# A change to a kernel

A Trainium2 kernel in raw Bass. Each change is traced through the code before it is run; then its result is given, and at the end why.

## The kernel

This version passes the check below. Parts that the changes do not touch are left out, as marked.

~~~python
from contextlib import ExitStack
import numpy as np
import concourse.bass as bass
from concourse import mybir
F32 = mybir.dt.float32
F32R = mybir.dt.float32r
I32 = mybir.dt.int32
U32 = mybir.dt.uint32
ALU = mybir.AluOpType
ACT = mybir.ActivationFunctionType
AX_X = mybir.AxisListType.X
P = 128
D = 256
KD = D // P
BATCH, SEQ = 4, 512
T = BATCH * SEQ
BLK = 512
NBLK = T // BLK
NT = T // P
HT = NT // 2
HEAD = 16
# ... lines 22 to 36 left out
FILLS = SLOTS // (P * FILL_ROWS)
SCATTERS = HT * TOPK0
FILL_DEPTH, SCATTER_DEPTH = 2, 4
W_EARLY = 13
W_CHUNKS = ((0, W_EARLY), (W_EARLY, 19), (19, 26), (26, E0))
W_PIECES = (1, 6, 7, 6)
EXPERT_BYTES = KD * 2 * F0 * 4
NB1 = HT * TOPK1 + E1 - 1
SLOTS1 = NB1 * P
SCATTERS1 = HT * TOPK1
CH = 32
NCH = SEQ // CH
GLA_SCALE = float(HEAD) ** -0.5
QUARTERS = 4
C_ID, C_HEADS, C_CAUSAL, C_NEGL, C_START = 0, P, 2 * P, 3 * P, 4 * P
C_TRI = C_START + SEQ
C_EPS = C_TRI + G1 * G1
C_HSEL = C_EPS + 1
C_THR = C_HSEL + NH
C_PIDX = C_THR + HT
C_ALL = C_PIDX + 1
V_BQ, V_GW, V_ROUTE0 = 0, 2, 4
V_ROUTE1 = V_ROUTE0 + KD * E0
V_ALL = V_ROUTE1 + KD * E1
R_BKV, R_BO, R_EB = 0, 2 * D, 3 * D
R_ALL = R_EB + E0
KVW = P + 2
SW = P + NH
STD_AT, WIDTH_AT, LOGITS_AT, ROUTE_AT = 0, 2, 6, 7
PLACE_AT = ROUTE_AT + 6
TABLE_AT = PLACE_AT + 2
KQ_AT, DECAY_AT, CHUNKS_AT = 0, 2, 8
MEAN_AT = CHUNKS_AT + NCH
OUT_AT = MEAN_AT + NBLK + 1
LAST_STEP = OUT_AT + 4 * NBLK
class Block:
    def __init__(self, layer, half, b, routed):
        self.layer, self.half, self.b, self.routed = layer, half, b, routed
        self.tile, self.part = HT * half + b // 2, b % 2
        self.g = self.n = self.before = self.added = 0
BLOCKS = [Block(0, _h, _b, True) for _h in range(2) for _b in range(NB)]
BLOCKS += [Block(1, 0, _b, False) for _b in range(2 * HT)] + [Block(1, 0, _b, True) for _b in range(NB1)]
BLOCKS += [Block(1, 1, _b, False) for _b in range(HT)] + [Block(1, 1, _b, True) for _b in range(NB1)]
BLOCKS += [Block(1, 1, _b, False) for _b in range(HT, 2 * HT)]
ROUTED = []
_added = 0
for _g, _k in enumerate(BLOCKS):
    _k.g, _k.n, _k.before, _k.added = _g, len(ROUTED), len(ROUTED), _added
    if _k.routed:
        ROUTED.append(_k)
    elif _k.part == 1:
        _added += 1
ALL_BLOCKS = len(BLOCKS)
LAYER0_BLOCKS = 2 * NB
SHARED1 = 2 * HT
GATHERS = 2 * SCATTERS + 2 * SCATTERS1
PREP_AT = (NB + 9 + SCATTERS * 4 // 5, LAYER0_BLOCKS + 3 + (SCATTERS - 1) * 2 // 5 + 1)
COMBINE_AT = {}
for _n in range(SCATTERS):
    COMBINE_AT.setdefault(NB + 8 + _n * 4 // 5, []).append(_n)
    COMBINE_AT.setdefault(LAYER0_BLOCKS + 3 + _n * 2 // 5, []).append(SCATTERS + _n)
for _n in range(SCATTERS1):
    COMBINE_AT.setdefault(PREP_AT[1] + TABLE_AT + 8 + _n * 2 // 3, []).append(2 * SCATTERS + _n)
    COMBINE_AT.setdefault(ALL_BLOCKS - HT + 3 + _n * 2 // 5, []).append(2 * SCATTERS + SCATTERS1 + _n)
RECUR_AT = PREP_AT[1] + LOGITS_AT + 2
END_AT = max(RECUR_AT + LAST_STEP, max(COMBINE_AT) + 1)
SLOT_SUMS_AT = (2, 9)
EXPERT_ROW_AT = (12, 14)
def needed(n):
    return n > 0
def build(nc, x_nat, w_attn, sh_gu, sh_dn, wgu0, wdn0, wgu1, wdn1, sh_gu1, sh_dn1, vecs, rows, consts, w_gla, out):
    with ExitStack() as ctx:
        def sem(name):
            return ctx.enter_context(nc.semaphore(name))
        def f(ap):
            return ap.bitcast(F32)
        banks = ctx.enter_context(nc.psum_tensor("banks", [P, 8, BLK], F32))
        bank = [banks[:, i, :] for i in range(8)]
        def region(start, limit):
            cursor = [start]
            def at(name, shape, dt=F32):
                size = 4
                for n in shape[1:]:
                    size *= n
                t = nc.alloc_sbuf_tensor_at(name, shape, dt, offset=cursor[0])
                cursor[0] += -(-size // 32) * 32
                assert cursor[0] <= limit, (name, cursor[0], limit)
                return t
            return at
        BASE, END = 4224, 229368 // 32 * 32
        XN_AT = BASE
        ACC_AT = XN_AT + 16384
        TOK_AT = ACC_AT + 16384
# ... lines 130 to 137 left out
        acc = main("acc", [P, NT, D])
# ... lines 139 to 186 left out
        w0 = early("w0", [P, KD, 4 * D])
# ... lines 188 to 196 left out
        at_ = early("a_turned", [P, KD, BLK])
# ... lines 198 to 224 left out
        kq = late("kq", [P, KD, 2, BATCH, P])
        q_bd = late("q_bd", [P, NCH, BATCH, CH])
        k_bd = late("k_bd", [P, NCH, BATCH, CH])
        e_bd = late("e_bd", [P, NCH, BATCH, CH])
# ... lines 229 to 231 left out
        x_chunk = late("x_chunk", [P, 2, KD, BATCH, CH])
# ... lines 233 to 240 left out
        w1_raw = free("w1_raw", [P, KD, 2 * HEAD + 2 * D])
        shw1 = free("shw1", [P, 2, KD, 2 * F0])
# ... lines 243 to 260 left out
        gla_in = sem("gla_in")
        wgu1_in = sem("wgu1_in")
        shared1_in = sem("shared1_in")
# ... lines 264 to 292 left out
        kv_biased = sem("kv_biased")
# ... lines 294 to 297 left out
        q_biased = sem("q_biased")
# ... lines 299 to 307 left out
        projected = sem("projected")
        attn_added = sem("attn_added")
# ... lines 310 to 362 left out
        block = ctx.enter_context(nc.Block())
# ... lines 364 to 370 left out
        def _(sp):
            def tokens_in(c):
                sp.dma_start(acc[:, 4 * c:4 * c + 4, :], x_nat[blk(c), :].rearrange("(j p) d -> p j d", p=P))\
                    .then_inc(x_in[c], 16)
            def fill(h):
                rows_ = xg[h].rearrange("(n p r) d -> n p (r d)", p=P, r=FILL_ROWS)
                for n in range(FILLS * h, FILLS * (h + 1)):
                    s = n % FILL_DEPTH
                    if n >= FILL_DEPTH:
                        sp.wait_ge(fill_in[s], 16 * (n // FILL_DEPTH))
                    sp.dma_start(rows_[n - FILLS * h], zeros[:]).then_inc(fill_in[s], 16)
            def experts_in(first, last, c):
                sp.dma_start(wgu[:, first:last], wgu0[:, first:last]).then_inc(w_in[c], 16)
            tokens_in(0)
            sp.dma_start(cst[:], consts).then_inc(const_in, 16)
            tokens_in(1)
            sp.dma_start(vec[:], vecs).then_inc(rows_in, 16)
            sp.dma_start(row[:], rows.partition_broadcast(P)).then_inc(rows_in, 16)
            sp.dma_start(shw[:], sh_gu).then_inc(shared_in, 16)
            tokens_in(2)
            tokens_in(3)
            sp.dma_start(shd[:], sh_dn).then_inc(shared_in, 16)
            sp.wait_ge(zeros_made, 1)
            fill(0)
            sp.dma_start(w0[:], w_attn).then_inc(w0_in, 16)
            experts_in(0, W_EARLY, 0)
            fill(1)
            for h in range(2):
                for first in range(0, NB1, FILL_ROWS):
                    r = min(FILL_ROWS, NB1 - first)
                    sp.dma_start(xg1[h][first * P:(first + r) * P, :].rearrange("(p r) d -> p (r d)", r=r),
                                 zeros[:, 0:r * D]).then_inc(fill1_in, 16)
            def block_rows(k):
                x, y = (xg, xg1)[k.layer], k.n % XB_RING
                if k.b == 0 and k.layer == 0:
                    for s in range(SCATTER_DEPTH):
                        sp.wait_ge(scat_in[s], 16 * of_ring(SCATTERS * (k.half + 1), s, SCATTER_DEPTH))
                elif k.b == 0:
                    sp.wait_ge(scat1_in[k.half], 16 * SCATTERS1)
                if k.n >= XB_RING:
                    sp.wait_ge(x_tp, k.n - XB_RING + 1)
                sp.dma_start(xb[:, y, :], x[k.half][k.b * P:(k.b + 1) * P, :]).then_inc(xb_in[y], 16)
            def down_weights(k):
                s = k.n % WD_RING
                src = (wdn0, wdn1)[k.layer]
                if k.layer == 0:
                    e = sp.value_load(table[0:1, k.half, k.b:k.b + 1], min_val=0, max_val=E0 - 1)
                else:
                    if k.b == 0:
                        sp.wait_ge(table1_done, k.half + 1)
                    e = sp.value_load(table1[0:1, k.half, k.b:k.b + 1], min_val=0, max_val=E1 - 1)
                if k.n >= WD_RING:
                    sp.wait_ge(d_mm, ROUTED[k.n - WD_RING].g + 1)
                sp.dma_start(wd[:, s].rearrange("p a n -> p (a n)"),
                             src[bass.ds(e, 1), :, :].rearrange("a p n -> p (a n)")).then_inc(wd_in[s], 16)
            def block_out(k):
                y = (yg, yg1)[k.layer][k.half]
                sp.wait_ge(y_done, k.n + 1)
                sp.dma_start(y[k.b * P:(k.b + 1) * P, :], yb[:, k.n % YB_RING, :]).then_inc(y_st[k.n % YB_RING], 16)
            sp.wait_ge(sh_dn_mm, NT)
            sp.wait_ge(slots_done, 2)
            sp.wait_ge(table_done, 2)
            for k in BLOCKS[0:4]:
                block_rows(k)
            for k in BLOCKS[0:2]:
                down_weights(k)
            sp.wait_ge(attn_added, NT)
            sp.wait_ge(wk_done, 2)
            for g in range(ALL_BLOCKS + 1):
                if g >= 1 and BLOCKS[g - 1].routed:
                    block_out(BLOCKS[g - 1])
                if g + 2 < ALL_BLOCKS and BLOCKS[g + 2].routed:
                    down_weights(BLOCKS[g + 2])
                if g + 4 < ALL_BLOCKS and BLOCKS[g + 4].routed:
                    block_rows(BLOCKS[g + 4])
# ... lines 446 to 455 stand in the diff
                    sp.dma_start(wgu_1[:, e:e + E1 // 2], wgu1[:, e:e + E1 // 2]).then_inc(wgu1_in, 16)
            for c in range(NBLK):
                sp.wait_ge(y_turned, 2 * c + 2)
                sp.wait_ge(combined, GATHERS if c >= 2 else GATHERS - SCATTERS1)
                sp.dma_start(out[blk(c), :].rearrange("(j p) d -> p j d", p=P), acc[:, 4 * c:4 * c + 4, :])\
                    .then_inc(stored, 16)
            sp.wait_ge(stored, 16 * NBLK)
        @block.gpsimd
        def _(pool):
            v = nc.gpsimd
            v.memset(zeros[:], 0.0).then_inc(zeros_made, 1)
            v.memset(mean_w[:], 1.0 / D)
            v.memset(ones[:], 1.0)
            v.memset(over[:], 1.0)
            v.memset(reset[:], 1.0).then_inc(pool_chain, 1)
            pool.wait_ge(pool_chain, 1)
            v.memset(reset[:, :, 0:1], 0.0).then_inc(const_made, 1)
            v.memset(reset1[:], 1.0).then_inc(pool_chain, 1)
            pool.wait_ge(pool_chain, 2)
            v.memset(reset1[:, :, 0:1], 0.0)
            v.memset(kv[:, :, :, :, P:KVW], 1.0).then_inc(const_made, 1)
            pool.wait_ge(rows_in, 32)
            for c in range(NBLK):
                pool.wait_ge(nat_normed, c + 1)
                x = acc[:, 4 * c:4 * c + 4, :]
                v.tensor_tensor(x, x, row[:, R_BO:R_BO + D].unsqueeze(1).to_broadcast([P, 4, D]), ALU.add)\
                    .then_inc(bo_added, 1)
            def rows_out(h):
# ... lines 484 to 486 left out
                for i in range(SCATTERS):
# ... lines 488 to 494 left out
                    elif i < SCATTERS // 2:
                        pool.wait_ge(sh_dn_mm, 5 + i // 3)
                    else:
                        pool.wait_ge(kv_mm, 1 + (i - SCATTERS // 2) // 2)
                    pool.indirect_dma_start(xg[h], bass.IndirectOffsetOnAxis(ap=slot_idx[:, t, k:k + 1], axis=0),
                                            tok[:, t, :], None).then_inc(scat_in[s], 16)
            def outputs_in(layer, h):
                per, y = (TOPK0, TOPK1)[layer], (yg, yg1)[layer][h]
                idx = (slot_idx, slot_idx1)[layer]
                done = NB * (h + 1) if layer == 0 else LAYER0_BLOCKS + NB1 * (h + 1)
                for s in range(YB_RING):
                    pool.wait_ge(y_st[s], 16 * of_ring(done, s, YB_RING))
                for i in range(HT * per):
                    n = HT * per * h + i + 2 * SCATTERS * layer
                    t, k = HT * h + i // per, i % per
                    if n >= YK_RING:
                        pool.wait_ge(combined, n - YK_RING + 1)
                    pool.indirect_dma_start(yk[:, n % YK_RING, :], None, y,
                                            bass.IndirectOffsetOnAxis(ap=idx[:, t, k:k + 1], axis=0))\
                        .then_inc(yk_in[n % YK_RING], 16)
            def rows_out1(h):
                pool.wait_ge(slots1_done, h + 1)
                pool.wait_ge(fill1_in, 16 * 2 * -(-NB1 // FILL_ROWS))
                for t in range(HT * h, HT * h + HT):
                    for k in range(TOPK1):
                        if h == 0:
                            pool.wait_ge(gu_mm, PREP_AT[0] + PLACE_AT + 3 + TOPK1 * t + k)
                        pool.indirect_dma_start(xg1[h], bass.IndirectOffsetOnAxis(ap=slot_idx1[:, t, k:k + 1], axis=0),
                                                tok[:, t, :], None).then_inc(scat1_in[h], 16)
            rows_out(0)
            rows_out(1)
            outputs_in(0, 0)
# ... lines 527 to 533 stand in the diff
            v.memset(kq[:], 0.0).then_inc(pool_chain, 1)
            pool.wait_ge(pool_chain, 3)
            raw = w1_raw[:, :, 0:2 * HEAD].rearrange("p k (w h) -> p k w h", w=2)
            for b in range(BATCH):
                v.tensor_copy(kq[:, :, :, b, 32 * b:32 * b + HEAD], raw).then_inc(kq_made, 1)
            rows_out1(1)
            outputs_in(1, 0)
            outputs_in(1, 1)
        @block.tensor
        def _(pe):
            eye = cst[:, C_ID:C_ID + P]
            everything = slice(None)
            def to_width(c, k):
                pe.wait_ge(nat_normed, c + 1)
                if c >= 1:
                    pe.wait_ge(normed, 2 * c + k - 1)
                for j in range(4):
                    mm = pe.transpose(bank[6 + k][:, j * P:(j + 1) * P],
                                      tok[:, 4 * c + j, k * P:(k + 1) * P], eye)
                mm.then_inc(width_tp, 1)
            def logits0(h):
                pe.wait_ge(rows_in, 32)
                pe.wait_ge(normed, 4 * h + 4)
                for t in range(HT):
                    for k in range(KD):
                        mm = pe.matmul(bank[7][:, t * E0:(t + 1) * E0],
# ... lines 560 to 613 left out
                    to_width(c, k)
            logits0(0)
            shared_gate(0)
            shared_up(0)
            for t in range(NT):
                if t + 1 < NT:
                    shared_gate(t + 1)
                shared_turn(t)
                if t + 1 < NT:
                    shared_up(t + 1)
                shared_down(t)
                if t == 0:
                    pe.wait_ge(score_done, 1)
                    for c in range(2, NBLK):
                        for k in range(KD):
                            to_width(c, k)
                    logits0(1)
                if t in SLOT_SUMS_AT:
                    slot_sums(SLOT_SUMS_AT.index(t))
                if t in EXPERT_ROW_AT:
                    expert_row(EXPERT_ROW_AT.index(t))
            def kv_product(t):
                b, j = divmod(t, 4)
                if t == 0:
                    pe.wait_ge(w0_in, 16)
# ... lines 639 to 646 stand in the diff
                mm.then_inc(kv_mm, 1)
# ... lines 648 to 653 stand in the diff
                mm.then_inc(q_mm, 1)
            def state_product(b, hb):
                pe.wait_ge(kv_full, b + 1)
                if b >= 1:
                    pe.wait_ge(state_masked, 2 * b)
                for j in range(4):
                    mm = pe.matmul(bank[4][:, hb * KVW:hb * KVW + P + 1], kv[:, b % 2, j, hb, 0:P],
                                   kv[:, b % 2, j, 2 + hb, 0:P + 1], start=j == 0, stop=j == 3,
                                   skip_group_check=True)
                mm.then_inc(state_mm, 1)
            def ratio_product(t):
                b, j = divmod(t, 4)
                pe.wait_ge(state_masked, 2 * b + 2)
                pe.wait_ge(q_full, b + 1)
                if t >= 1:
                    pe.wait_ge(attn_nat, t)
                else:
                    pe.wait_ge(sh_added, NT)
                for hb in range(2):
                    mm = pe.matmul(bank[5][:, hb * SW:(hb + 1) * SW], qf[:, b % 2, hb, j * P:(j + 1) * P],
                                   state[:, hb, :], start=True, stop=True, skip_group_check=True)
                mm.then_inc(ratio_mm, 1)
            def attn_turn(b, k):
                pe.wait_ge(attn_nat, 4 * b + 4)
                if b >= 1:
                    pe.wait_ge(attn_turned, 2 * (b - 1) + k + 1)
                elif k == 0:
                    pe.wait_ge(table_done, 2)
                for j in range(4):
                    mm = pe.transpose(bank[6 + k][:, j * P:(j + 1) * P], a_nat[:, j, k * P:(k + 1) * P], eye)
                mm.then_inc(attn_tp, 1)
            def out_product(t):
# ... lines 686 to 696 stand in the diff
                pe.wait_ge(xb_in[k.n % XB_RING], 16 * (k.n // XB_RING + 1))
                if k.n >= 1:
                    pe.wait_ge(xt_done, k.n)
                for c in range(KD):
                    mm = pe.transpose(bank[4][:, c * P:(c + 1) * P], xb[:, k.n % XB_RING, c * P:(c + 1) * P], eye)
                mm.then_inc(x_tp, 1)
            expert = [None, None]
            def block_expert(k):
                if k.layer == 0:
                    expert[k.g % 2] = pe.value_load(table[0:1, k.half, k.b:k.b + 1], min_val=0, max_val=E0 - 1)
                elif k.routed:
                    if k.b == 0:
                        pe.wait_ge(table1_done, k.half + 1)
                    expert[k.g % 2] = pe.value_load(table1[0:1, k.half, k.b:k.b + 1], min_val=0, max_val=E1 - 1)
            def block_up(k, c):
# ... lines 712 to 717 stand in the diff
                    if c == 0:
                        for part, (first, _) in enumerate(W_CHUNKS):
                            if k.g == first:
                                pe.wait_ge(w_in[part], 16 * W_PIECES[part])
                    rows_ = xt[:, k.n % 2, c, :]
                    weights = wgu[:, bass.ds(expert[k.g % 2], 1), c, :].rearrange("p a n -> p (a n)")
                elif k.routed:
                    if c == 0 and k.b == 0:
                        pe.wait_ge(wgu1_in, 32)
                    rows_ = xt[:, k.n % 2, c, :]
# ... lines 728 to 734 stand in the diff
                mm = pe.matmul(bank[2 + k.g % 2][:, 0:2 * F0], rows_, weights,
                               start=c == 0, stop=c == 1, skip_group_check=True)
                if c == 1:
                    mm.then_inc(gu_mm, 1)
            def block_hidden_turn(k):
                pe.wait_ge(hid_done, k.g + 1)
                if k.g >= 1:
                    pe.wait_ge(ht_done, k.g)
                for c in range(2):
                    mm = pe.transpose(bank[6][0:FH, c * P:(c + 1) * P], hb_[:, k.g % 2, c * FH:(c + 1) * FH], eye)
                mm.then_inc(ht_tp, 1)
            def block_down(k):
                pe.wait_ge(ht_done, k.g + 1)
                start = k.routed or k.part == 0
                if k.routed:
                    pe.wait_ge(wd_in[k.n % WD_RING], 16 * (k.n // WD_RING + 1))
                if start and k.before:
                    pe.wait_ge(y_done, k.before)
                if start and k.added:
                    pe.wait_ge(sh1_added, k.added)
                for c in range(2):
                    weights = wd[:, k.n % WD_RING, c, :] if k.routed else shd1[:, k.part, c, :]
                    mm = pe.matmul(bank[7][:, 0:D], ht[:, k.g % 2, c, :], weights, start=start and c == 0,
                                   stop=c == 1 and (k.routed or k.part == 1), skip_group_check=True)
                mm.then_inc(d_mm, 1)
            for b in range(BATCH + 1):
                if b < BATCH:
                    kv_product(4 * b)
                    kv_product(4 * b + 1)
                for j in range(4):
                    if b < BATCH and j < 2:
# ... lines 766 to 768 left out
                if b < BATCH:
# ... lines 770 to 774 left out
                if b < BATCH:
# ... lines 776 to 781 left out
            def prepare(h, n, end):
# ... lines 783 to 797 left out
                elif n == LOGITS_AT:
# ... lines 799 to 806 left out
                elif n == PLACE_AT:
# ... lines 808 to 814 left out
                elif n == TABLE_AT:
                    pe.wait_ge(expert1_done, h + 1)
                    pe.matmul(side[0:1, 2 * P:2 * P + NB1], e_col1[:, h, :], cst[:, C_ID:C_ID + NB1],
                              start=True, stop=True, skip_group_check=True).then_inc(table1_mm, 1)
            def recurrence_product(w):
                pe.wait_ge(normed1, 2 * QUARTERS)
                pe.wait_ge(kq_made, BATCH)
                for b in range(BATCH):
# ... lines 823 to 862 left out
            def gate_product(c, m):
# ... lines 864 to 868 left out
                for k in range(KD):
                    pe.matmul(bank[m][:], w1_raw[:, k, 2 * HEAD + D + m * P:2 * HEAD + D + (m + 1) * P],
                              xn[:, k, blk(c)], start=k == 0, stop=False, skip_group_check=True)
                for k in range(KD):
                    mm = pe.matmul(bank[m][:], w1_raw[:, k, 2 * HEAD + m * P:2 * HEAD + (m + 1) * P],
# ... lines 874 to 886 left out
            def recur(n, end):
# ... lines 888 to 890 left out
                elif KQ_AT <= n < KQ_AT + 2:
                    recurrence_product(n - KQ_AT)
                elif CHUNKS_AT <= n < MEAN_AT:
                    chunk_front(n - CHUNKS_AT)
                elif MEAN_AT <= n < MEAN_AT + NBLK:
                    mean_square(n - MEAN_AT)
                elif OUT_AT <= n < LAST_STEP:
                    c, part = divmod(n - OUT_AT, 4)
                    if part < 2:
                        gate_product(c, part)
                    else:
                        output_turn(c, part - 2)
# ... lines 903 to 906 left out
            block_turn(BLOCKS[0])
            block_turn(BLOCKS[1])
            block_expert(BLOCKS[0])
            block_expert(BLOCKS[1])
            block_up(BLOCKS[0], 0)
            block_up(BLOCKS[0], 1)
            for g in range(END_AT):
                nxt = BLOCKS[g + 1] if g + 1 < ALL_BLOCKS else None
                if nxt:
                    block_up(nxt, 0)
                if g < ALL_BLOCKS:
                    block_hidden_turn(BLOCKS[g])
                if nxt:
                    block_up(nxt, 1)
                if g + 2 < ALL_BLOCKS:
                    block_expert(BLOCKS[g + 2])
                if g + 2 < ALL_BLOCKS and BLOCKS[g + 2].routed:
                    block_turn(BLOCKS[g + 2])
                steps(g, 0)
                if g < ALL_BLOCKS:
                    block_down(BLOCKS[g])
                steps(g, 1)
        @block.scalar
        def _(act):
# ... lines 931 to 975 left out
            def query_bias(b, m):
# ... lines 977 to 980 left out
                v.activation(qf[:, b % 2, m, :], bank[2 + m], ACT.Identity, bias=vec[:, V_BQ + m:V_BQ + m + 1])\
                    .then_inc(q_biased, 1)
# ... lines 983 to 986 left out
            def attn_out(b, k):
# ... lines 988 to 990 left out
                v.copy(at_[:, k, :], bank[6 + k]).then_inc(attn_turned, 1)
            for b in range(BATCH + 1):
                if b < BATCH:
# ... lines 994 to 1015 left out
            def prepare(h, n, end):
# ... lines 1017 to 1022 left out
                elif WIDTH_AT <= n < LOGITS_AT:
# ... lines 1024 to 1027 left out
                elif n == ROUTE_AT:
# ... lines 1029 to 1036 left out
            def o_out(i):
                act.wait_ge(o_mm, i + 1)
                for m in range(KD):
                    cp = v.copy(o_t[:, m, :].rearrange("p (b c s) -> p c b s", b=BATCH, s=CH)[:, i],
                                bank[1][:, m * P:(m + 1) * P].rearrange("p (b s) -> p b s", b=BATCH))
# ... lines 1042 to 1047 left out
            def recur(n, end):
# ... lines 1049 to 1053 left out
                elif n == KQ_AT:
                    act.wait_ge(gla_kq_mm, 1)
                    v.activation(rec_q[:], bank[0][:], ACT.Silu).then_inc(gla_act, 1)
                elif n == KQ_AT + 1:
# ... lines 1058 to 1061 left out
                elif CHUNKS_AT <= n < MEAN_AT:
                    chunk_act(n - CHUNKS_AT)
                elif n == MEAN_AT + NBLK:
                    act.wait_ge(ms_mm, NBLK)
                    v.activation(rms[:], bank[0][:, 0:NT], ACT.Sqrt, bias=eps).then_inc(rms_std, 1)
                elif OUT_AT <= n < LAST_STEP and (n - OUT_AT) % 4 < 2:
# ... lines 1068 to 1076 left out
            block_turned(BLOCKS[0])
            block_turned(BLOCKS[1])
            block_silu(BLOCKS[0])
            for g in range(END_AT):
                if g + 1 < ALL_BLOCKS:
                    block_silu(BLOCKS[g + 1])
                if g + 2 < ALL_BLOCKS and BLOCKS[g + 2].routed:
                    block_turned(BLOCKS[g + 2])
                steps(g, 0)
                if g < ALL_BLOCKS and BLOCKS[g].routed:
                    block_result(BLOCKS[g])
                steps(g, 1)
        @block.vector
        def _(dve):
# ... lines 1091 to 1096 left out
            def stats(tiles):
                for t in tiles:
                    last = v.bn_stats(bn[:, t, :], acc[:, t, :])
# ... lines 1100 to 1103 left out
            def normalise(t, out):
                return v.tensor_scalar(out, acc[:, t, :], mean_var[:, t, 0:1], rstd[:, t:t + 1],
# ... lines 1106 to 1115 left out
            def route0(h, piece):
# ... lines 1117 to 1120 left out
                if piece == 0:
                    dve.wait_ge(score_done, h + 1)
                    eb = row[:, R_EB:R_EB + E0].unsqueeze(1).to_broadcast([P, HT, E0])
                    link(v.tensor_tensor(pk, scr, eb, ALU.add))
# ... lines 1125 to 1133 left out
                    link(v.tensor_tensor(gr, one, two, ALU.add))
                elif piece == 1:
# ... lines 1136 to 1142 left out
                elif piece == 2:
# ... lines 1144 to 1147 left out
                elif piece == 3:
# ... lines 1149 to 1151 left out
                elif piece == 4:
# ... lines 1153 to 1155 left out
                elif piece == 5:
                    link(v.tensor_tensor(rp, chosen, scr, ALU.mult))
                    link(v.tensor_reduce(total[:, :, 0], rp, AX_X, ALU.add))
                elif piece == 6:
                    link(v.tensor_scalar(total, total, 1e-20, None, ALU.add))
# ... lines 1161 to 1163 left out
            def choose(h):
# ... lines 1165 to 1171 left out
                v.tensor_tensor_scan(upto[:].rearrange("p e t -> p (e t)"), reset[:].rearrange("p e t -> p (e t)"),
                                     mask[:, h].rearrange("p e t -> p (e t)"), 0.0, ALU.mult, ALU.add)\
                    .then_inc(upto_done, 1)
            def place(h):
# ... lines 1176 to 1181 left out
                link(v.tensor_reduce(nb, over[:], AX_X, ALU.add))
                link(v.tensor_tensor_scan(end, ones[:, 0:E0], nb, 0.0, ALU.mult, ALU.add))
                link(v.tensor_tensor(base, end, nb, ALU.subtract))
                link(v.tensor_scalar(base, base, float(P), 1.0, ALU.mult, ALU.add))
                link(v.tensor_tensor(slot[:, h], bank[7][:, 0:D].rearrange("p (t e) -> p t e", e=E0),
                                     base.unsqueeze(1).to_broadcast([P, HT, E0]), ALU.add))
# ... lines 1188 to 1191 left out
                v.tensor_scalar(slot_idx[:, tiles], top_slot[:, tiles], -1.0, None, ALU.add).then_inc(slots_done, 1)
            def block_experts(h):
                link(v.tensor_scalar(is_end[:, h], ends[:, h], cst[:, C_PIDX:C_PIDX + 1], None, ALU.is_le))
                link(v.tensor_reduce(e_col[:, h], is_end[:, h], AX_X, ALU.add))
# ... lines 1196 to 1199 left out
            def slot_weights(h):
# ... lines 1201 to 1205 left out
                ins = v.tensor_reduce(wk[:, tiles], wk_eq[:], AX_X, ALU.add)
# ... lines 1207 to 1232 left out
            def shared_add(t):
                dve.wait_ge(sh_dn_mm, t + 1)
                dve.wait_ge(bo_added, t // 4 + 1)
                v.tensor_tensor(acc[:, t, :], bank[5 + t % 2][:, 0:D], acc[:, t, :], ALU.add)\
# ... lines 1237 to 1254 left out
            def kv_bias(t):
# ... lines 1256 to 1259 left out
                v.tensor_tensor(kv[:, b % 2, j, :, 0:P], bank[j % 2].rearrange("p (g n) -> p g n", n=P),
                                row[:, R_BKV:R_BKV + 2 * D].rearrange("p (g n) -> p g n", n=P), ALU.add)\
                    .then_inc(kv_biased, 1)
                dve.wait_ge(kv_biased, t + 1)
                v.tensor_scalar(kvx[:, j, :].rearrange("p (g n) -> p g n", n=P), kv[:, b % 2, j, 0:2, 0:P],
                                0.0, None, ALU.min).then_inc(kv_min, 1)
            def query_min(b, m):
                u = 2 * b + m
                dve.wait_ge(q_biased, u + 1)
                v.tensor_scalar(qx[:, m, :], qf[:, b % 2, m, :], 0.0, None, ALU.min).then_inc(q_min, 1)
            def elu_plus_one(values, exps):
                return v.scalar_tensor_tensor(out=values, in0=values, scalar=0.0, in1=exps,
                                              op0=ALU.max, op1=ALU.add)
            def keys_full(b):
                dve.wait_ge(kv_exped, b + 1)
                for g in range(2):
                    last = elu_plus_one(kv[:, b % 2, :, g, 0:P], kvx[:, :, g * P:(g + 1) * P])
                last.then_inc(kv_full, 1)
            def queries_full(b):
                dve.wait_ge(q_exped, b + 1)
                elu_plus_one(qf[:, b % 2], qx[:]).then_inc(q_full, 1)
            def mask_state(b, hb):
                dve.wait_ge(state_mm, 2 * b + 2)
                if b >= 1:
                    dve.wait_ge(ratio_mm, 4 * b)
                own_ = bank[4][:, hb * KVW:hb * KVW + P + 1]
                v.tensor_tensor(state[:, hb, 0:P], own_[:, 0:P], cst[:, C_HEADS:C_HEADS + P], ALU.mult)
                v.tensor_scalar(state[:, hb, P:SW], cst[:, C_HSEL:C_HSEL + NH], own_[:, P:P + 1], None,
                                ALU.mult).then_inc(state_masked, 1)
            def ratio(t):
                both = bank[5][:, 0:2 * SW].rearrange("p (a n) -> p a n", a=2)
                dve.wait_ge(ratio_mm, t + 1)
                link(v.tensor_scalar(inv[:], both[:, :, P:SW], TINY, None, ALU.add))
                link(v.reciprocal(inv[:], inv[:]))
                if t >= 4:
                    dve.wait_ge(attn_tp, t // 4 * 2)
                v.tensor_tensor(a_nat[:, t % 4].rearrange("p (a h e) -> p a h e", a=2, h=NH),
                                both[:, :, 0:P].rearrange("p a (h e) -> p a h e", h=NH),
# ... lines 1298 to 1304 stand in the diff
                    kv_bias(4 * b + 1)
                for j in range(4):
                    if b < BATCH and j < 2:
                        kv_bias(4 * b + 2 + j)
                    if b >= 1:
                        ratio(4 * (b - 1) + j)
                if b < BATCH:
                    query_min(b, 0)
                    query_min(b, 1)
                    keys_full(b)
                    queries_full(b)
                    mask_state(b, 0)
                    mask_state(b, 1)
                if b >= 1:
                    for j in range(4):
                        attn_add(4 * (b - 1) + j)
                if b < 2:
                    slot_weights(b)
            def block_hidden_turned(k):
                dve.wait_ge(ht_tp, k.g + 1)
                if k.g >= 2:
                    dve.wait_ge(d_mm, k.g - 1)
                v.tensor_copy(ht[:, k.g % 2].rearrange("p c n -> p (c n)"), bank[6][0:FH, 0:D]).then_inc(ht_done, 1)
            def block_hidden(k):
                dve.wait_ge(sg_done, k.g + 1)
                if k.g >= 2:
# ... lines 1331 to 1333 left out
            def block_shared(k):
                dve.wait_ge(d_mm, k.g + 1)
                v.tensor_tensor(acc[:, k.tile, :], bank[7][:, 0:D], acc[:, k.tile, :], ALU.add).then_inc(sh1_added, 1)
            def combine(n):
                layer = int(n >= 2 * SCATTERS)
                t, k = divmod(n - 2 * SCATTERS * layer, (TOPK0, TOPK1)[layer])
# ... lines 1340 to 1342 left out
                v.scalar_tensor_tensor(out=acc[:, t, :], in0=yk[:, n % YK_RING, :],
                                       scalar=(wk, wk1)[layer][:, t, k:k + 1], in1=acc[:, t, :],
                                       op0=ALU.mult, op1=ALU.add).then_inc(combined, 1)
# ... lines 1346 to 1351 left out
                return tuple(wide1[:, a, 0:HT * n * n].rearrange("p (t a b) -> p t a b", t=HT, a=n) for a in range(2))
            def group_order(gr):
                a, b = wide(G1)
                mine = gr.unsqueeze(3).to_broadcast([P, HT, G1, G1])
                other = gr.unsqueeze(2).to_broadcast([P, HT, G1, G1])
                tri = cst[:, C_TRI:C_TRI + G1 * G1].rearrange("p (a b) -> p a b", b=G1).unsqueeze(1)\
                    .to_broadcast([P, HT, G1, G1])
                v.tensor_tensor(a, other, mine, ALU.is_gt)
                link(v.tensor_tensor(b, other, mine, ALU.is_equal))
                link(v.tensor_tensor(b, b, tri, ALU.mult))
                link(v.tensor_tensor(a, a, b, ALU.add))
            def route1(h, n):
                tiles = slice(HT * h, HT * h + HT)
                w8, ex, total, masked = score1[:, tiles], pick1[:, tiles], tot1[:, tiles], rep1[:, tiles]
                two = ex.rearrange("p t (g e) -> p t g e", g=G1)
                gr, best, rest = group1[:, tiles], top1[:, tiles], rank1[:, tiles]
                if n == LOGITS_AT:
                    dve.wait_ge(logits1_done, h + 1)
                    link(v.tensor_copy(w8, bank[5][:, 0:HT * E1].rearrange("p (t e) -> p t e", e=E1)))
                    link(v.tensor_reduce(total[:, :, 0], w8, AX_X, ALU.max))
                    v.tensor_tensor(w8, w8, total.to_broadcast([P, HT, E1]), ALU.subtract).then_inc(score1_done, 1)
                elif n == ROUTE_AT:
                    dve.wait_ge(softmax_exp, h + 1)
                    link(v.tensor_reduce(total[:, :, 0], ex, AX_X, ALU.add))
                    link(v.reciprocal(total, total))
                    link(v.tensor_tensor(ex, ex, total.to_broadcast([P, HT, E1]), ALU.mult))
                    link(v.tensor_tensor(gr, two[:, :, :, 0], two[:, :, :, 1], ALU.max))
                elif n == ROUTE_AT + 1:
                    group_order(gr)
                elif n == ROUTE_AT + 2:
                    link(v.tensor_reduce(rest[:, :, 0:G1], wide(G1)[0], AX_X, ALU.add))
                    link(v.tensor_scalar(gr, rest[:, :, 0:G1], float(TOPG1), None, ALU.is_lt))
                    link(v.tensor_tensor(masked.rearrange("p t (g e) -> p t g e", g=G1), two,
                                         gr.unsqueeze(3).to_broadcast([P, HT, G1, E1 // G1]), ALU.mult))
                elif n == ROUTE_AT + 3:
                    for t in range(HT):
                        last = v.max(best[:, t, :], masked[:, t, :])
                    link(last)
                    link(v.memset(best[:, :, TOPK1:8], 3e38))
                elif n == ROUTE_AT + 4:
                    for t in range(HT):
                        last = v.match_replace(rest[:, t, :], best[:, t, :], masked[:, t, :], -3e38)
                    link(last)
                elif n == ROUTE_AT + 5:
                    chosen = mask1[:].rearrange("p e t -> p t e")
                    if h:
                        dve.wait_ge(slot1_mm, h)
                    link(v.tensor_tensor(chosen, rest, masked, ALU.not_equal))
                    v.tensor_tensor_scan(upto1[:].rearrange("p e t -> p (e t)"),
                                         reset1[:].rearrange("p e t -> p (e t)"),
                                         mask1[:].rearrange("p e t -> p (e t)"), 0.0, ALU.mult, ALU.add)\
                        .then_inc(upto1_done, 1)
                elif n == PLACE_AT:
                    chosen = mask1[:].rearrange("p e t -> p t e")
                    dve.wait_ge(slot1_mm, h + 1)
                    link(v.tensor_tensor(over1[:], bank[5][:, P:P + E1].unsqueeze(2).to_broadcast([P, E1, HT]),
                                         cst[:, C_THR:C_THR + HT].unsqueeze(1).to_broadcast([P, E1, HT]), ALU.is_gt))
                    link(v.tensor_reduce(n_blocks1[:], over1[:], AX_X, ALU.add))
                    link(v.tensor_tensor_scan(ends1[:], ones[:, 0:E1], n_blocks1[:], 0.0, ALU.mult, ALU.add))
                    link(v.tensor_tensor(bases1[:], ends1[:], n_blocks1[:], ALU.subtract))
                    link(v.tensor_scalar(bases1[:], bases1[:], float(P), 1.0, ALU.mult, ALU.add))
                    link(v.tensor_tensor(slot1[:], bank[5][:, 0:HT * E1].rearrange("p (t e) -> p t e", e=E1),
                                         bases1[:].unsqueeze(1).to_broadcast([P, HT, E1]), ALU.add))
                    link(v.tensor_tensor(slot1[:], slot1[:], chosen, ALU.mult))
                    for t in range(HT):
                        m = v.max(top_slot1[:, HT * h + t, :], slot1[:, t, :])
                    link(m)
                    v.tensor_scalar(slot_idx1[:, tiles], top_slot1[:, tiles, 0:TOPK1], -1.0, None, ALU.add)\
                        .then_inc(slots1_done, 1)
                elif n == PLACE_AT + 1:
                    link(v.tensor_scalar(is_end1[:], ends1[:], cst[:, C_PIDX:C_PIDX + 1], None, ALU.is_le))
                    link(v.tensor_reduce(e_col1[:, h], is_end1[:], AX_X, ALU.add))
                    v.tensor_scalar(e_col1[:, h], e_col1[:, h], float(E1 - 1), None, ALU.min)\
                        .then_inc(expert1_done, 1)
                elif n == TABLE_AT:
                    dve.wait_ge(table1_mm, h + 1)
                    v.tensor_copy(table1[0:1, h, 0:NB1], bank[5][0:1, 2 * P:2 * P + NB1]).then_inc(table1_done, 1)
# ... lines 1429 to 1433 left out
                    v.tensor_reduce(wk1[:, tiles], wk1_eq[:], AX_X, ALU.add).then_inc(wk1_done, 1)
# ... lines 1435 to 1448 left out
            def decays(part):
# ... lines 1450 to 1452 left out
                if part == 0:
# ... lines 1454 to 1456 left out
                    link(v.tensor_tensor_scan(run[:], decay, first, 0.0, ALU.mult, ALU.add))
                elif part == 1:
                    link(v.reciprocal(first[:, 0:h], run[:, 0:h]))
                elif part == 2:
                    link(v.reciprocal(first[:, h:SEQ], run[:, h:SEQ]))
                elif part == 3:
# ... lines 1463 to 1469 left out
                else:
                    dve.wait_ge(decays_done, 1)
                    dve.wait_ge(bd_clear, 1)
                    for b in range(2 * (part - 4), 2 * (part - 4) + 2):
# ... lines 1474 to 1476 left out
                    if part == 5:
                        cp.then_inc(gla_ready, 1)
            def chunk_values(i):
                if i >= 2:
                    dve.wait_ge(v_tp, i - 1)
                v.tensor_copy(x_chunk[:, i % 2], xn[:].rearrange("p k (b c s) -> p c k b s", b=BATCH, s=CH)[:, i])\
# ... lines 1483 to 1489 left out
            def chunk_state(i):
# ... lines 1491 to 1494 left out
                v.scalar_tensor_tensor(out=s_st[:, (i + 1) % 2, :], in0=s_st[:, i % 2, :],
                                       scalar=run[:, (i + 1) * CH - 1:(i + 1) * CH], in1=bank[0][:, 0:D],
                                       op0=ALU.mult, op1=ALU.add).then_inc(s_done, 1)
            def output(c, m):
# ... lines 1499 to 1501 left out
                elif c >= 2:
# ... lines 1503 to 1506 left out
            def output_add(c, a):
                dve.wait_ge(y1_tp, 2 * c + a + 1)
                for j in range(2):
                    t = 4 * c + 2 * a + j
                    last = v.scalar_tensor_tensor(out=acc[:, t, :], in0=bank[5][:, j * D:(j + 1) * D],
                                                  scalar=rms[:, t:t + 1], in1=acc[:, t, :],
                                                  op0=ALU.mult, op1=ALU.add)
                last.then_inc(y_turned, 1)
            def recur(n, end):
# ... lines 1516 to 1528 left out
                if OUT_AT <= n < LAST_STEP:
                    c, part = divmod(n - OUT_AT, 4)
                    if part < 2:
                        output(c, part)
                    else:
                        output_add(c, part - 2)
# ... lines 1535 to 1538 left out
            block_hidden(BLOCKS[0])
            for g in range(END_AT):
                if g < ALL_BLOCKS:
                    block_hidden_turned(BLOCKS[g])
                if g + 1 < ALL_BLOCKS:
                    block_hidden(BLOCKS[g + 1])
                steps(g, 0)
                for n in COMBINE_AT.get(g, ()):
                    combine(n)
                if g < ALL_BLOCKS and not BLOCKS[g].routed and BLOCKS[g].part == 1:
                    block_shared(BLOCKS[g])
# ... lines 1550 to 1580 left out
def kernel(**inputs):
# ... lines 1582 to 1592 left out
    data = {
# ... lines 1594 to 1601 left out
        "sh_gu1": _gate_up(*halves),
# ... lines 1603 to 1606 left out
        "w_gla": _by_partition(np.concatenate([a[f"L1_attn_{n}"].T for n in ("Wq", "Wk", "Wog", "Wig")], axis=1)),
# ... lines 1608 to 1617 left out
    return np.ascontiguousarray(got).reshape(BATCH, SEQ, D)
~~~

## The check

Each version is built for the chip and then run in the instruction-level simulator with its race detector on. The run must end, and the outputs must be finite and agree with the reference within bounds. A version can fail by a data race, a semaphore race, a deadlock, NaN or inf, wrong values, a read of memory that it has not written, or a refusal by the build. The simulator fills memory that was never written with NaN and refuses most reads of bytes that still belong to an earlier tile.

## Change 1, to the kernel above

~~~diff
--- before.py
+++ after.py
@@ -446,10 +446,14 @@
                 if W_EARLY + g < E0:
                     e = W_EARLY + g
                     experts_in(e, e + 1, next(c for c, (_, last) in enumerate(W_CHUNKS) if e < last))
-                if g == 16:
-                    sp.dma_start(shw1[:], sh_gu1).then_inc(shared1_in, 16)
+                if g in (32, 38):
+                    part = (32, 38).index(g)
+                    sp.dma_start(shw1[:, part], sh_gu1[:, part]).then_inc(shared1_in, 16)
+                if g == 44:
                     sp.dma_start(shd1[:], sh_dn1).then_inc(shared1_in, 16)
-                    sp.dma_start(w1_raw[:], w_gla).then_inc(gla_in, 16)
+                if g in (50, 56):
+                    k = (50, 56).index(g)
+                    sp.dma_start(w1_raw[:, k], w_gla[:, k]).then_inc(gla_in, 16)
                 if g in (NB + 68, NB + 74):
                     e = E1 // 2 * (NB + 68, NB + 74).index(g)
                     sp.wait_ge(gu_mm, NB + 64)
@@ -527,7 +531,7 @@
             rows_out1(0)
             outputs_in(0, 1)
             pool.wait_ge(gu_mm, LAYER0_BLOCKS)
-            pool.wait_ge(gla_in, 16)
+            pool.wait_ge(gla_in, 32)
             for z in (q_bd, k_bd, e_bd):
                 v.memset(z[:], 0.0)
             v.memset(s_st[:, 0, :], 0.0).then_inc(bd_clear, 1)
@@ -639,8 +643,6 @@
                     pe.wait_ge(sh_hid, NT)
                 if t >= 2:
                     pe.wait_ge(kv_biased, t - 1)
-                if b >= 2 and j < 2:
-                    pe.wait_ge(attn_added, 4 * (b - 2) + 3 + j)
                 for k in range(KD):
                     mm = pe.matmul(bank[j % 2][:], xn[:, k, t * P:(t + 1) * P], w0[:, k, D:3 * D],
                                    start=k == 0, stop=k == 1)
@@ -648,6 +650,8 @@
             def query_product(b, m):
                 if b >= 1:
                     pe.wait_ge(q_biased, 2 * (b - 1) + m + 1)
+                if b >= 2:
+                    pe.wait_ge(attn_added, 4 * (b - 2) + 3 + m)
                 for k in range(KD):
                     mm = pe.matmul(bank[2 + m][:], w0[:, k, m * P:(m + 1) * P], xn[:, k, blk(b)],
                                    start=k == 0, stop=k == 1)
@@ -686,11 +690,11 @@
                 b, j = divmod(t, 4)
                 pe.wait_ge(attn_turned, 2 * b + 2)
                 if j < 2:
-                    pe.wait_ge(kv_biased, min(4 * b + 8, NT))
+                    pe.wait_ge(q_biased, min(2 * (b + 1) + j + 1, 2 * BATCH))
                 if t >= 2:
                     pe.wait_ge(attn_added, t - 1)
                 for k in range(KD):
-                    mm = pe.matmul(bank[j % 2][:, 0:D], at_[:, k, j * P:(j + 1) * P], w0[:, k, 3 * D:4 * D],
+                    mm = pe.matmul(bank[2 + j % 2][:, 0:D], at_[:, k, j * P:(j + 1) * P], w0[:, k, 3 * D:4 * D],
                                    start=k == 0, stop=k == 1)
                 mm.then_inc(projected, 1)
             def block_turn(k):
@@ -712,6 +716,8 @@
                 if c == 0:
                     if k.g >= 2:
                         pe.wait_ge(hid_done, k.g - 1)
+                    else:
+                        pe.wait_ge(attn_added, NT)
                     if k.routed:
                         pe.wait_ge(xt_done, k.n + 1)
                 if k.layer == 0:
@@ -728,7 +734,7 @@
                     weights = wgu_1[:, bass.ds(expert[k.g % 2], 1), c, :].rearrange("p a n -> p (a n)")
                 else:
                     if c == 0 and k.b == 0:
-                        pe.wait_ge(shared1_in, 32)
+                        pe.wait_ge(shared1_in, 48)
                         pe.wait_ge(normed1, QUARTERS * (k.half + 1))
                     rows_ = xn[:, c, k.tile * P:(k.tile + 1) * P]
                     weights = shw1[:, k.part, c, :]
@@ -1298,7 +1304,7 @@
                                 inv[:].unsqueeze(3).to_broadcast([P, 2, NH, HEAD]), ALU.mult).then_inc(attn_nat, 1)
             def attn_add(t):
                 dve.wait_ge(projected, t + 1)
-                v.tensor_tensor(acc[:, t, :], bank[t % 2][:, 0:D], acc[:, t, :], ALU.add).then_inc(attn_added, 1)
+                v.tensor_tensor(acc[:, t, :], bank[2 + t % 2][:, 0:D], acc[:, t, :], ALU.add).then_inc(attn_added, 1)
             for b in range(BATCH + 1):
                 if b < BATCH:
                     kv_bias(4 * b)
~~~

### Trace

1. Inventory, in diff order.
- SP loop: the three loads at `g == 16` become two `shw1[:, part]` loads at 32 and 38, `shd1` at 44, and two `w1_raw[:, k]` loads at 50 and 56. `shared1_in` now totals 48, `gla_in` 32.
- Pool: the `gla_in` wait goes from 16 to 32.
- `kv_product`: the `attn_added` wait is removed (banks 0, 1).
- `query_product`: for `b >= 2`, waits `attn_added` at 4(b-2)+3+m (banks 2, 3).
- `out_product`: output moves to bank `2 + j % 2`, and the `kv_biased` wait becomes a `q_biased` wait.
- `block_up`: g 0 and 1 wait `attn_added` at NT = 16.
- `block_up`, shared: `shared1_in` goes from 32 to 48.
- `attn_add`: reads bank `2 + t % 2`.

2. Load shapes. `shw1` is [P, 2, KD, 2*F0], so `shw1[:, part]` is [P, KD, 2*F0]. The old code copied the whole of `sh_gu1` into `shw1[:]`, so dimension 1 of the source has the two parts. `w1_raw` is [P, KD, 2*HEAD + 2*D], so slice k is [P, 544]. The indices 0 and 1 cover KD = 256 // 128 = 2. All bytes formerly loaded are still loaded.

3. Do the intermediate semaphore values matter? The Trainium skill's DMA page warns that when several DMAs in flight share one semaphore, an intermediate count does not say which one landed. `shared1_in` gets 16+16+16 = 48 and its printed wait is 48; `gla_in` gets 16+16 = 32 and its printed wait is 32. Both are full totals, so every increment is needed.

4. Does another reader of `w1_raw` miss the second load? Pool waits 32, then copies into `kq` with `kq_made`. The PE in `recurrence_product` has `pe.wait_ge(kq_made, BATCH)`, a wait that follows Pool's `gla_in` wait of 32. `gate_product` reads `w1_raw` at `OUT_AT` steps, later in PE order. Its own lines 864 to 868 are left out, but the PE has the order from `kq_made` by then.

5. Does SP reach g = 56 in time? The first shared reader is the layer 1 block at g = `LAYER0_BLOCKS` = 2*NB. The sizes come from lines left out, but `W_PIECES` gives 6 pieces of one expert for 26 to E0, so E0 = 32. `PREP_AT` and the old loads at `NB + 68` with `wait_ge(gu_mm, NB + 64)` also place layer 0 past that point, since those are to be read in layer 1. In its loop up to g = 56 SP has waited only for `block_out` through block 55, earlier weight rings and earlier row rings. None of these depends on `shared1_in` or `gla_in`. No cycle arises.

6. Could the later writes into the `free` area hit live bytes? The former owners were already done at g = 16, and the later issue points are ordered behind that one on SP. `shw1`, `shd1` and `w1_raw` are separate allocations with readers only in layer 1 in the printed lines.

7. Banks 0 and 1 after the removal. Printed users in this phase are now only kv products. For t = 2, bank 0 needs `kv_bias(0)`: wait `kv_biased` at 1. For t = 8, previous user t = 6: the wait is 7, which is tile 6 biased. For t = 15, previous user 13: wait 14. The removed `attn_added` wait guarded out products in banks 0 and 1, which have left.

8. Did the removed wait guard other buffers? `kv[:, b % 2]` is written by DVE for b = 2 after `mask_state(0, ...)`, which waited `state_mm` at 2, so the PE reads of batch 0 are complete. `kvx` is rewritten after `keys_full(b-1)`, which waited `kv_exped`. `qf[:, 0]` is written by ACT for b = 2 after the query product, which still waits `attn_added` at 3 or 4. Tile 0's add and its successors lie behind the ratio products of batch 0. `a_nat` keeps its `attn_tp` wait in `ratio`. The guard on `at_` is in lines 988 to 990, left out and unchanged; it concerned the out products, not the kv products.

9. Bank 2 and 3 sequence.
- q(0,m), then q(1,m) after `q_biased` at m+1.
- out 0: `q_biased` at min(2*1+0+1, 8) = 3, exactly q(1,0) read from bank 2. out 1: 4, q(1,1) from bank 3.
- out 2 and 3: `attn_added` at 1 and 2, tiles 0 and 1 read.
- q(2,0): `attn_added` at 3, tile 2 read from bank 2. q(2,1): 4, tile 3.
- out 4: `q_biased` at 5, q(2,0). out 5: 6.
- q(3,0): `attn_added` at 7, tile 6. q(3,1): 8.
- out 8: 7; out 9: 8. out 12 and 13: clamped to 8, and `attn_added` at 11 and 12 covers tiles 10 and 11.

Each writer waits for the last reader of its bank. `query_min` reads `qf`, so ACT's `query_bias` is the only PSUM reader of q in print. `attn_add` has t % 2 equal to j % 2, because 4b is even.

10. Is there a deadlock in `out_product(0)` waiting for q(1,0)? The PE must issue query products of b = 1 before out products of batch 0. The body of lines 766 to 781 is left out. The old wait `kv_biased` at 4b+8 and DVE's order (`queries_full(b)` and `mask_state(b)` before `attn_add(4*(b-1)+j)`) agree with queries first, but do not prove the PE order. Printed DVE order is compatible: `query_min(1)` needs no `attn_add`. For b = 2, q(2,0) waits for adds of batch 0, which DVE finishes at the end of its b = 1 trip, before any b = 2 work. No cycle is visible.

11. Handover to blocks. `block_turn` of blocks 0 and 1 writes bank 4; `ratio_product(12)` waited `state_masked` at 8, so the last state was read. `block_up(BLOCKS[0], 0)` writes bank 2 and now waits `attn_added` at 16; tiles 14 and 15 are read. Block 1 has the same wait for bank 3. From g = 2 the `hid_done` wait takes over. The call with c = 1 follows the one with c = 0 on the in-order PE. Adds need no block, so 16 is reached.

12. Banks 6 and 7. `out_product` still waits `attn_turned` at 2b+2, so at b = 3 both banks have been read before blocks use them. Banks 0 and 1 are reused only at later `recur` steps, after `kv_full` at 4 and thus every kv bias.

13. Values. The matmul operands, `start` and `stop` of `out_product` are unchanged, and each group opens with `start` in a bank with no other open group: the preceding q group there closed at k = 1. Numerics stay the same.

14. Weighing. No fault follows from the printed lines. The riskiest new access is the out product into bank 2 right after a query product used it; `pe.wait_ge(q_biased, min(2 * (b + 1) + j + 1, 2 * BATCH))` closes it, with `attn_added` at 4(b-2)+3+m on the way back. What stays open is the PE issue order of query and out products in the lines left out, where a deadlock would arise if reversed. The forecast is a pass.

Verdict before the run: it passes the check (chance of passing: 88 in 100).

### Result

The version passed the check. It also gave the right result on a Trainium2 chip.

## Why change 1 passed

A near version failed with a data race:

~~~text
PsumBankConflict: PSUM bank conflict (core 0): PE WRITE(banks) and the earlier DVE READ(banks) both use PSUM bank 2, partitions 0-31, and nothing orders them: the earlier instruction is DVE instruction #363 and engine PE is only synchronized with DVE instructions through #362.
Prior Instruction I-19978 : DVE TensorTensor wait:S[projected]>=15 out=[dt.float32@acc_50_set+3584:[[4096, 128], [1, 256]]] in=[dt.float32@banks_set+1024:[[4096, 128], [1, 256]], dt.float32@acc_50_set+3584:[[4096, 128], [1, 256]]] op=AluOpType.add  update:S[attn_added]++1
[cut]
~~~

From that version to this one (the hunks that bear on the fault; 4 others are left out):

~~~diff
--- before.py
+++ after.py
@@ -719,4 +717,6 @@
                     if k.g >= 2:
                         pe.wait_ge(hid_done, k.g - 1)
+                    else:
+                        pe.wait_ge(attn_added, NT)
                     if k.routed:
                         pe.wait_ge(xt_done, k.n + 1)
~~~

The easiest place to break is the handover from attention to the expert blocks. Change 1 moves the out products to `bank[2 + j % 2]`, which `attn_add` reads on DVE. `block_up` writes `bank[2 + k.g % 2]`, so blocks 0 and 1 start on those same banks. The PE's last earlier wait on the adds is in `out_product(15)`: `pe.wait_ge(attn_added, t - 1)`, which is 14 and covers tiles 0 to 13 only. The reads of tile 14 (bank 2) and tile 15 (bank 3) are left open. The branch for g below 2, `pe.wait_ge(attn_added, NT)`, waits for 16 and closes both. From g = 2 on, `hid_done` guards the bank.

The near version lacks that branch. Its message names a DVE add with `projected>=15` at `acc` offset 3584 = 14 × 256, so tile 14, and a PE write to bank 2. PE is synchronized only through DVE #362, and the read is #363. The PE write is likely `block_up(BLOCKS[0], 0)`. The deciding rule is in the message: two engines on one bank and partitions with nothing ordering them. The Trainium skill's PSUM page gives the same hazard per bank and quadrant.

Within the attention loop, the `q_biased` wait and the `attn_added` wait in `query_product` keep the shared banks apart.

The trace in hindsight. The forecast was right. Step 11 decided it: the new 16-count wait protects tiles 14 and 15 before blocks 0 and 1 write banks 2 and 3. Step 9 recounts correctly for the traffic between query and out products.

Step 8 has one false word: the query product "still waits `attn_added`". That wait is new there; the change took it from `kv_product` and set it at 4(b-2)+3+m, so 3 and 4 for b = 2. The conclusion stands.

Step 10 left the PE order of query and out products open; the pass settles that no deadlock arises in the simulator, and the chip run also gave the right result. Step 8 on `at_`, and step 6 on former owners of the memory, rested on left-out lines or inference.

To carry over. When a PSUM output moves to banks that a later phase also writes, count the wait before that phase's first write to each bank: a rolling wait such as `t - 1` leaves the last two readers uncovered.
